# A change to a kernel

A Trainium2 kernel in raw Bass. Each change is traced through the code before it is run; then its result is given, and at the end why.

## The inputs

From the reference program:

~~~python
kernel_name = 'mk_macaron_d1_jaxref_r4_aebc8a'
_drawn_inputs = setup_inputs
def setup_inputs(seed: int=0):
    np.random.seed(seed)
    _w = jnp.asarray
    def _L0_attn_setup():
        import jax, jax.numpy as jnp
        import numpy as np
        NUM_HEADS = 16
        LN_EPS = 1e-05
        FEAT_EPS = 0.0001
        key = jax.random.key(seed)
        ks = jax.random.split(key, 4)
        B, L, D = (2, 512, 256)
        scale = 0.02
        return {'x': jax.random.normal(ks[0], (B, L, D), dtype=jnp.float32), 'Wqkv': jax.random.normal(ks[1], (3 * D, D), dtype=jnp.float32) * scale, 'bqkv': jnp.zeros((3 * D,), dtype=jnp.float32), 'Wout': jax.random.normal(ks[2], (D, D), dtype=jnp.float32) * scale, 'bout': jnp.zeros((D,), dtype=jnp.float32), 'gamma': jnp.ones((D,), dtype=jnp.float32), 'beta': jnp.zeros((D,), dtype=jnp.float32)}
    _L0_attn_in = _L0_attn_setup()
    def _L0_ffn_setup():
        import jax, jax.numpy as jnp
        import numpy as np
        BLOCK = 16
        _GRID = jnp.array([0.0, 0.5, 1.0, 1.5, 2.0, 3.0, 4.0, 6.0], dtype=jnp.float32)
        _MID = jnp.array([0.25, 0.75, 1.25, 1.75, 2.5, 3.5, 5.0], dtype=jnp.float32)
        def fp4_quant_dequant(x):
            shape = x.shape
            xb = x.reshape(shape[:-1] + (shape[-1] // BLOCK, BLOCK))
            scale = jnp.max(jnp.abs(xb), axis=-1, keepdims=True) / 6.0
            scale = jnp.maximum(scale, jnp.float32(1e-12))
            xn = xb / scale
            idx = jnp.searchsorted(_MID, jnp.abs(xn))
            q = _GRID[idx] * jnp.sign(xn) * scale
            return q.reshape(shape)
        def fp4_linear(x, w):
            xq = fp4_quant_dequant(x)
            wq = fp4_quant_dequant(w)
            return jnp.einsum('bsk,nk->bsn', xq, wq)
        key = jax.random.key(seed)
        k1, k2, k3, k4 = jax.random.split(key, 4)
        H, I = (256, 704)
        x = jax.random.normal(k1, (4, 1024, H), dtype=jnp.float32)
        w_gate = jax.random.normal(k2, (I, H), dtype=jnp.float32) * 0.02
        w_up = jax.random.normal(k3, (I, H), dtype=jnp.float32) * 0.02
        w_down = jax.random.normal(k4, (H, I), dtype=jnp.float32) * 0.02
        return {'x': x, 'w_gate': w_gate, 'w_up': w_up, 'w_down': w_down}
    _L0_ffn_in = _L0_ffn_setup()
    _d = {'L0_attn_x': _L0_attn_in['x'], 'L0_attn_Wqkv': _L0_attn_in['Wqkv'], 'L0_attn_bqkv': _L0_attn_in['bqkv'], 'L0_attn_Wout': _L0_attn_in['Wout'], 'L0_attn_bout': _L0_attn_in['bout'], 'L0_attn_gamma': _L0_attn_in['gamma'], 'L0_attn_beta': _L0_attn_in['beta'], 'L0_ffn_w_gate': _L0_ffn_in['w_gate'], 'L0_ffn_w_up': _L0_ffn_in['w_up'], 'L0_ffn_w_down': _L0_ffn_in['w_down']}
    _x0 = _d['L0_attn_x']
    _d['L0_attn_x'] = jax.random.normal(jax.random.fold_in(jax.random.key(seed), 1), (16, 1024, 256), dtype=_x0.dtype)
    del _x0
    return _d
def setup_inputs(seed=0):
    import zlib
    import numpy as np
    out = dict(_drawn_inputs(seed))
    spreads = {'L0_attn_bqkv': (0.0, 0.1),
     'L0_attn_bout': (0.0, 0.1),
     'L0_attn_gamma': (1.0, 0.2),
     'L0_attn_beta': (0.0, 0.1)}
    factors = {'L0_ffn_w_gate': 3.281, 'L0_ffn_w_up': 3.259, 'L0_ffn_w_down': 3.286}
    for name, (base, spread) in spreads.items():
        noise = np.random.default_rng([zlib.crc32(name.encode()), seed]).standard_normal(out[name].shape)
        drawn = base * np.exp(spread * noise) if base else spread * noise
        out[name] = jnp.asarray(drawn.astype(out[name].dtype))
    for name, factor in factors.items():
        out[name] = (out[name] * factor).astype(out[name].dtype)
    return out
~~~

## The kernel

This version passes the check below. Parts that the changes do not touch are left out, as marked.

~~~python
from contextlib import ExitStack
from dataclasses import dataclass
from typing import Callable
import math
import concourse.bass as bass
from concourse import mybir
F32 = mybir.dt.float32
F16 = mybir.dt.float16
BF16 = mybir.dt.bfloat16
I16 = mybir.dt.int16
I32 = mybir.dt.int32
ALU = mybir.AluOpType
ACT = mybir.ActivationFunctionType
AXX = mybir.AxisListType.X
RMAX = bass.bass_isa.ReduceOp.max
P = 128
D = 256
DC = D // P
INNER = 704
SUB = P // 2
BLK = 16
XB = D // BLK
HB = INNER // BLK
HEADS, E = 16, 16
LN_EPS = 1e-5
FEAT_EPS = 1e-4
MIN_SCALE = 1e-12
EXP_MASK = 0x7F800000
HALF_MIN = 2.0 ** -14
TO_CODE = 1.5 * 2.0 ** 32
RPOW2_BITS = float((2 * 127 + 14) << 23)
WS = 2.0 ** 13
HL = 2 * INNER
HLC = HL // P
HIC = -(-INNER // P)
GU_SLICES = [(0, 512), (512, 1024), (1024, 2 * INNER)]
def blocks(ap):
    return ap.rearrange("p (b k) -> p b k", k=BLK)
def over_block(ap, n):
    return ap.unsqueeze(2).to_broadcast([ap.shape[0], n, BLK])
def column(ap, t):
    return ap[:, bass.ds(t, 1)]
def valid(t, n):
    return not isinstance(t, int) or 0 <= t < n
TURN = 8
ATTN_TURN = 4
def in_order(eng, step, first, end):
    for i in range(first, end):
        step(eng, i, i % 2)
def in_turns(eng, step, first, end, turn):
    with eng.Fori(first, end - turn + 1, turn) as i:
        for k in range(turn):
            step(eng, i + k, (first + k) % 2)
FIRST, DEPTH = 12, 6
def stages(eng, N, ffn_0, attn, ffn_1, ffn_ahead=6):
    first, ahead = FIRST, 4
    def loop_end(n_ahead, begin, turn):
        return begin + (N - n_ahead - begin) // turn * turn
# ... lines 59 to 72 left out
def macaron(nc, x, wqkv, bqkv, wout, bout, gamma, beta, wg, wu, wd, out):
    B, L, _ = x.shape
    N = B * L // P
    CH = L // P
    x_t = x.rearrange("b (c p) d -> (b c) p d", p=P)
    out_t = out.rearrange("b (c p) d -> (b c) p d", p=P)
    with ExitStack() as whole:
        def sem(name):
            return whole.enter_context(nc.semaphore(name))
        def sbuf(name, shape, dt=F32, scope=whole):
            return scope.enter_context(nc.sbuf_tensor(name, shape, dt))
# ... lines 84 to 95 left out
        A = attention_constants(sbuf, N)
        area = (nc.sbuf_base + 31) // 32 * 32
        sbuf("stage_area", [P, (nc.sbuf_usable_end - nc.sbuf_base) // 4 - 16])
        def at(name, offset, shape, dt=F32):
            return nc.alloc_sbuf_tensor_at(name, shape, dt, offset=area + offset)
# ... lines 101 to 265 left out
def prepare_ffn(nc, sem, scratch, wg, wu, wd, wgu_hi, wgu_lo, wd_hi, wd_lo, unscale, ident, ident16, minus_half, eps, minus_one, offsets):
    COLS = DC * INNER
    NB = COLS // BLK
    RT = INNER // SUB
    GATE_UP, DOWN = (0, 1), 2
    PREPARED = 9
    with ExitStack() as scope:
        names = ("gate", "up", "down")
        taken = 0
        def sb(shape, dt=F32):
            nonlocal taken
            cols = math.prod(shape[1:]) * (1 if dt == F32 else 0.5)
            first, taken = taken, taken + -(-int(cols) // 8) * 8
            part = scratch[0:shape[0], first:first + int(cols)]
            return part if dt == F32 else part.bitcast(dt)
        raw = [sb([P, COLS]) for _ in names]
        scale, inv = [[sb([P, NB]) for _ in names] for _ in range(2)]
# ... lines 283 to 292 left out
        first_tile = scope.enter_context(nc.psum_tensor("ps_first_tile", [P, 3, 512]))
        ps = scope.enter_context(nc.psum_tensor("ps_prep", [P, 5, 1024], F16))
# ... lines 295 to 303 left out
        def load_gate_up(sp):
            for w, src in zip(GATE_UP, (wg, wu)):
                for kc in range(DC):
                    sp.dma_start(raw[w][kc * SUB:(kc + 1) * SUB].rearrange("p (t k) -> p t k", t=RT),
                                 src[:, kc * P:(kc + 1) * P].rearrange("(t p) k -> p t k", p=SUB)).then_inc(loaded[w], 16)
        def load_down(sp):
            sp.dma_start(raw[DOWN].rearrange("p (t k) -> p t k", t=DC), wd.rearrange("(t p) k -> p t k", p=P)).then_inc(loaded[DOWN], 16)
# ... lines 311 to 328 left out
        def mark(ins):
            nonlocal n_step
            n_step += 1
            ins.then_inc(step, 1)
        def then(dve, ins):
            mark(ins)
            dve.wait_ge(step, n_step)
        def scales(dve, w):
            if w == 0:
                dve.wait_ge(zeroed, PREPARED)
                dve.wait_ge(ident_done, 4)
            dve.wait_ge(loaded[w], 16 if w == DOWN else 16 * DC)
            then(dve, nc.vector.tensor_reduce(inv[w], blocks(raw[w]), AXX, ALU.max, apply_absolute_value=True))
            nc.vector.tensor_reduce(top[w // DOWN][:, w:w + 1], inv[w], AXX, ALU.max).then_inc(top_ready, 1)
            then(dve, nc.vector.tensor_scalar(scale[w], inv[w], 1.0 / (6.0 * HALF_MIN), MIN_SCALE / HALF_MIN, ALU.mult, ALU.max))
            nc.vector.reciprocal(inv[w], scale[w]).then_inc(inv_ready, 1)
        def quotients(pool, w):
            pool.wait_ge(inv_ready, w + 1)
            nc.gpsimd.tensor_tensor(blocks(raw[w]), blocks(raw[w]), over_block(inv[w], NB), ALU.mult).then_inc(y_ready, 1)
        def tops(dve, n):
            dve.wait_ge(top_turned, n + 1)
            most = gtop[:, n:n + 1]
            then(dve, nc.vector.tensor_reduce(most, ps_tops[n][0], AXX, ALU.max))
            then(dve, nc.vector.tensor_scalar(most, most, 1e-30, None, ALU.max))
            then(dve, nc.vector.tensor_scalar(most.bitcast(I32), most.bitcast(I32), EXP_MASK, None, ALU.bitwise_and))
            nc.vector.tensor_scalar(diag[n], ident[:, 0:4], most, None, ALU.mult).then_inc(diag_ready, 1)
        def powers(dve, first, end):
            at = slice(first, end)
            dve.wait_ge(pow_ready, first // DOWN + 1)
            then(dve, nc.vector.tensor_copy(pow2[:, at], ps_tops[first // DOWN][1][:, at]))
            then(dve, nc.vector.reciprocal(up2[:, at], pow2[:, at]))
            mark(nc.vector.tensor_scalar(up2[:, at], up2[:, at], WS, None, ALU.mult))
            if first == DOWN:
                then(dve, nc.vector.tensor_scalar(unscale[:, at], pow2[:, at], 1.0 / WS, 0.5 * HALF_MIN, ALU.mult, ALU.mult))
            else:
                then(dve, nc.vector.tensor_scalar(unscale[:, at], pow2[:, at], 1.0 / WS, None, ALU.mult))
        def values(dve, w):
            dve.wait_ge(odd_ready, w + 1)
            mark(nc.vector.tensor_scalar(q[w].bitcast(I16), odd[w].bitcast(I16), TO_CODE, TO_CODE, ALU.add, ALU.subtract))
            then(dve, nc.vector.tensor_scalar(scale[w], scale[w], up2[:, w:w + 1], None, ALU.mult))
            nc.vector.tensor_tensor(blocks(raw[w]), blocks(q[w]), over_block(scale[w], NB), ALU.mult).then_inc(val_ready, 1)
        def by_chunk(w):
            return raw[w].rearrange("p (c h) -> p c h", c=DC) if w == DOWN else raw[w]
        def upper(act, w):
            act.wait_ge(val_ready, w + 1)
            if w == DOWN:
                nc.scalar.activation(hi_down[:, :, 0:INNER], by_chunk(w), ACT.Copy)
                nc.scalar.activation(hi_down[:, :, INNER:], by_chunk(w)[:, :, 0:SUB], ACT.Copy).then_inc(hi_ready, 1)
            else:
                nc.scalar.activation(hi[w], raw[w], ACT.Copy).then_inc(hi_ready, 1)
        def lower(dve, w):
            dve.wait_ge(val_ready, w + 1)
            dve.wait_ge(hi_ready, w + 1)
            if w == DOWN:
                nc.vector.tensor_tensor(lo_down[:, :, 0:INNER], by_chunk(w), hi_down[:, :, 0:INNER], ALU.subtract).then_inc(lo_ready[w], 1)
            else:
                nc.vector.tensor_tensor(lo[w], raw[w], hi[w], ALU.subtract).then_inc(lo_ready[w], 1)
# ... lines 386 to 392 left out
        def turn_tops(pe, n):
            if n == 0:
                pe.wait_ge(ident_done, 4)
            pe.wait_ge(top_ready, DOWN + n)
            nc.tensor.transpose(ps_tops[n][0], top[n], ident[:]).then_inc(top_turned, 1)
        def all_powers(pe, n):
            pe.wait_ge(diag_ready, n + 1)
            nc.tensor.matmul(ps_tops[n][1], ones, diag[n], start=True, stop=True).then_inc(pow_ready, 1)
# ... lines 401 to 414 left out
        def turn_hi(sp):
            sp.wait_ge(hi_ready, DOWN + 1)
            for t in range(DC):
                at = slice(t * P, (t + 1) * P)
                sp.dma_start_transpose(wd_hi[:, 0:HIC, at], hi_down[:, t, :]).then_inc(turned, 16)
                sp.dma_start_transpose(wd_hi[:, HIC:HLC, at], hi_down[:, t, SUB:INNER]).then_inc(turned, 16)
        def turn_lo(sp):
            sp.wait_ge(lo_ready[DOWN], 1)
            for t in range(DC):
                sp.dma_start_transpose(wd_lo[:, :, t * P:(t + 1) * P], lo_down[:, t, :]).then_inc(turned, 16)
        def down_turned(eng):
            eng.wait_ge(turned, 3 * DC * 16)
        def rounds(act, w):
            if w == 0:
                act.wait_ge(zeroed, PREPARED)
            act.wait_ge(y_ready, w + 1)
            nc.scalar.activation(quarter[w], raw[w], ACT.Identity, bias=offsets[:, 0:1], scale=4.0 / HALF_MIN).then_inc(quarter_ready, 1)
            act.wait_ge(quarter_ready, w + 1)
            nc.scalar.activation(odd[w], quarter[w], ACT.Identity, bias=offsets[:, 1:2], scale=HALF_MIN / 4.0).then_inc(odd_ready, 1)
        def from_bank(s):
            return ps[:, s % 3, 0:len(sets[s][2]) * P].rearrange("p (t c j) -> p c t j", c=DC, j=SUB)
        def copies_hi(act):
            for s in range(4):
                act.wait_ge(set_turned, s + 1)
                nc.scalar.activation(sets[s][3], from_bank(s), ACT.Copy).then_inc(hi_copied, 1)
        def copies_lo(dve):
            for s in range(4, 8):
                dve.wait_ge(set_turned, s + 1)
                nc.vector.tensor_copy(sets[s][3], from_bank(s)).then_inc(lo_copied, 1)
        def drained(eng):
            eng.wait_ge(hi_copied, 4)
            eng.wait_ge(lo_copied, 4)
# ... lines 447 to 449 left out
FFN_SEMS = ("added", "neg_mean", "var", "var_eps", "rstd", "shift", "xn", "x_scale_hi", "x_scale_lo", "x_split", "turn", "xT_even", "xT_odd",
            "gate_done", "up_done", "silu", "h", "h_scale_hi", "h_unscale", "h_scale_lo", "h_split", "hT_even", "hT_odd",
            "down_done", "h_top", "h_pow2", "h_rpow2", "amax", "scale", "inv", "y", "quarter", "odd", "q")
X_AHEAD = 4
W = INNER + D
def ffn_places(**first):
    places, at = {}, 45696
    for name, size in (("h_unscale", 512), ("neg_mean", 4), ("var", 4), ("rstd", 4), ("shift", 4), ("scale", 4 * (W // BLK)), ("h_scale_hi", 2 * HB), ("h_scale_lo", 4 * HB), ("h_top", 4), ("h_pow2", 4), ("h_rpow2", 4)):
        size = -(-size // 32) * 32
        if name in ("h_unscale", "h_top"):
            places[name], at = at, at + size
        else:
            places[name], at = (at, at + size), at + 2 * size
    return places | first
FFN_PLACES = (ffn_places(hT=(0, 2816), h_hl=(5632, 8448), q=(11264, 13184), hx=(15104, 18944), y=22784, quarter=26624, odd=28544, silu=30464, xT=(33280, 34304),
# ... lines 465 to 467 left out
def ffn(nc, S, T, at, N, half, x_sb, x_t, out_t, wgu_hi, wgu_lo, wd_hi, wd_lo, unscale, minus_half, eps, minus_one, offsets,
        x_loaded, attn_added, stored):
    base, round_base = half * N, half * (N + X_AHEAD)
    with ExitStack() as scope:
        place = FFN_PLACES[half]
        def sb(name, shape, dt=F32):
            return at(f"ffn{half}_{name}", place[name], shape, dt)
        def pair(name, shape, dt=F32):
            return [at(f"ffn{half}_{name}{j}", place[name][j], shape, dt) for j in range(2)]
        def psum(name, shape, dt=F32):
            return scope.enter_context(nc.psum_tensor(f"ffn{half}_{name}", shape, dt))
# ... lines 479 to 483 left out
        scale = pair("scale", [P, W // BLK])
# ... lines 485 to 506 left out
        def ready(eng, name, t, k=1, per=1):
            eng.wait_ge(S[name], (t + base) * per + k)
        def freed(eng, name, t, bufs, per=1):
            before = t + base - bufs + 1
            if not (isinstance(before, int) and before <= 0):
                eng.wait_ge(S[name], before * per)
        def turned(eng, name, t, par):
            eng.wait_ge(S[name + ("_even", "_odd")[par]], (t + base - par) * 8 + 16)
        def turned_before(eng, name, t, par):
            if not (isinstance(t + base, int) and t + base < 2):
                turned(eng, name, t - 2, par)
        def round_ready(eng, name, r):
            eng.wait_ge(S[name], r + X_AHEAD + round_base + 1)
        def round_freed(eng, name, r, bufs):
            before = r + X_AHEAD + round_base - bufs + 1
            if not (isinstance(before, int) and before <= 0):
                eng.wait_ge(S[name], before)
        def in_round(r):
            if not valid(r, N) and not valid(r + X_AHEAD, N):
                return None
            return slice(0 if valid(r, N) else INNER, W if valid(r + X_AHEAD, N) else INNER)
        def blocks_in(cols):
            return slice(cols.start // BLK, cols.stop // BLK)
        def load(sp, t):
            if not (isinstance(t, int) and t == 0):
                sp.wait_ge(x_loaded, t * 16)
                sp.sem_inc(S["turn"], 1)
            sp.dma_start(x_sb[:, t, :], x_t[t]).then_inc(x_loaded, 16)
# ... lines 535 to 555 left out
        def vector_step(dve, i, par):
# ... lines 557 to 580 left out
                nc.vector.tensor_scalar(scale[par][:, at], amax[:, at], 1.0 / (6.0 * HALF_MIN), MIN_SCALE / HALF_MIN, ALU.mult, ALU.max).then_inc(S["scale"], 1)
            if valid(ta, N):
                ready(dve, "down_done", ta)
                ready(dve, "h_unscale", ta)
                nc.vector.scalar_tensor_tensor(x_sb[:, ta, :], ps_down[:, 0:D], column(h_unscale, ta), x_sb[:, ta, :], ALU.mult, ALU.add).then_inc(S["added"], 1)
            if front:
                round_ready(dve, "scale", i)
                nc.vector.reciprocal(inv[:, at], scale[par][:, at]).then_inc(S["inv"], 1)
            if valid(tx, N):
                freed(dve, "x_split", tx, 2)
                nc.vector.tensor_scalar(x_scale_hi[par][:], amax[:, HB:], 1.0 / (6.0 * HALF_MIN), MIN_SCALE / HALF_MIN, ALU.mult, ALU.max).then_inc(S["x_scale_hi"], 1)
            if valid(th, N):
                nc.vector.tensor_reduce(h_top[:], scale[par][:, 0:HB], AXX, ALU.max).then_inc(S["h_top"], 1)
            if back:
                round_ready(dve, "odd", i - 1)
                if valid(th - 1, N):
                    freed(dve, "h_split", th - 1, 2)
                if valid(tx - 1, N):
                    freed(dve, "x_split", tx - 1, 2)
                nc.vector.tensor_scalar(q[oth][:, back].bitcast(I16), odd[:, back].bitcast(I16), TO_CODE, TO_CODE, ALU.add, ALU.subtract).then_inc(S["q"], 1)
            if valid(th, N):
                ready(dve, "h_top", th)
# ... lines 603 to 608 left out
            if valid(th, N):
                ready(dve, "h_pow2", th)
                nc.vector.tensor_scalar(h_rpow2[par][:].bitcast(I32), h_pow2[par][:].bitcast(I32), -1.0, RPOW2_BITS, ALU.mult, ALU.add).then_inc(S["h_rpow2"], 1)
        def gpsimd_step(pool, i, par):
            th, tx, ts = i - 2, i + 2, i + 5
            oth = 1 - par
            if valid(ts, N):
                ready(pool, "var", ts)
                freed(pool, "xn", ts, 2)
                nc.gpsimd.tensor_tensor(rstd[oth][:], var[oth][:], eps[:], ALU.add).then_inc(S["var_eps"], 1)
            if valid(tx, N):
                round_ready(pool, "q", i - 2)
# ... lines 621 to 632 left out
            if valid(th, N):
# ... lines 634 to 636 left out
                nc.gpsimd.tensor_tensor(blocks(h_hl[par][:, 0:INNER]), blocks(q[par][:, 0:INNER]), over_block(h_scale_hi[par][:], HB), ALU.mult)
                nc.gpsimd.tensor_tensor(blocks(h_hl[par][:, INNER:]), blocks(q[par][:, 0:INNER]), over_block(h_scale_lo[par][:], HB), ALU.mult).then_inc(S["h_split"], 1)
        def scalar_step(act, i, par):
            oth = 1 - par
            tg, ts, tm, tn = i, i - 1, i + 6, i + 5
            back = in_round(i - 1)
            if valid(tg, N):
                ready(act, "gate_done", tg)
                freed(act, "h", tg, 1)
                nc.scalar.activation(silu[:], ps_gu[par][:, 0:INNER], ACT.Silu, scale=unscale[:, 0:1]).then_inc(S["silu"], 1)
            if back:
                round_ready(act, "y", i - 1)
                round_freed(act, "odd", i - 1, 1)
                nc.scalar.activation(quarter[:, back], y[:, back], ACT.Identity, bias=offsets[:, 0:1], scale=4.0 / HALF_MIN).then_inc(S["quarter"], 1)
            if valid(tm, N):
                if half == 1 and isinstance(tm, int) and tm == 0:
# ... lines 653 to 658 left out
                freed(act, "shift", tm, 2)
                nc.scalar.activation(scaled_x[:], x_sb[:, tm, :], ACT.Copy, scale=-1.0 / (16.0 * D), accum_out=neg_mean[par][:]).then_inc(S["neg_mean"], 1)
            if valid(tm, N):
                ready(act, "neg_mean", tm)
                freed(act, "var_eps", tm, 2)
            if valid(ts, N):
                ready(act, "h_rpow2", ts)
                freed(act, "h_split", ts, 2)
                nc.scalar.activation(h_scale_hi[oth][:], scale[oth][:, 0:HB], ACT.Copy, scale=h_rpow2[oth][:]).then_inc(S["h_scale_hi"], 1)
                nc.scalar.activation(column(h_unscale, ts), h_pow2[oth][:], ACT.Copy, scale=unscale[:, 2:3]).then_inc(S["h_unscale"], 1)
            if valid(tm, N):
                nc.scalar.activation(squares[par][:], x_sb[:, tm, :], ACT.Square, bias=neg_mean[par][:], scale=1.0 / 16.0, accum_out=var[par][:]).then_inc(S["var"], 1)
            if valid(tn, N):
                if half == 1 and isinstance(tn, int) and tn < 2:
# ... lines 673 to 676 left out
            if back:
                round_ready(act, "quarter", i - 1)
                round_freed(act, "q", i - 1, 1)
                if half == 1 and isinstance(i, int) and i == 1 - X_AHEAD:
                    act.wait_ge(T["num_done"], N)
                nc.scalar.activation(odd[:, back], quarter[:, back], ACT.Identity, bias=offsets[:, 1:2], scale=HALF_MIN / 4.0).then_inc(S["odd"], 1)
            if valid(tn, N):
                nc.scalar.activation(hx[oth][:, INNER:], x_sb[:, tn, :], ACT.Identity, bias=shift[oth][:], scale=rstd[oth][:]).then_inc(S["xn"], 1)
        def tensor_step(pe, i, par):
            tg, td = i, i - 4
            if valid(tg, N):
# ... lines 688 to 694 left out
                for s, (a, b) in enumerate(GU_SLICES):
                    for n, (c, w, k) in enumerate(terms):
                        last = nc.tensor.matmul(ps_gu[par][:, a:b], xT[par][:, c, :], w[:, k, a:b], start=(n == 0), stop=(n == len(terms) - 1))
                    if s == 1:
                        last.then_inc(S["gate_done"], 1)
                last.then_inc(S["up_done"], 1)
            if valid(td, N):
                if half == 1 and isinstance(td, int) and td == 0:
# ... lines 703 to 706 left out
                for n, (c, w) in enumerate(terms):
                    last = nc.tensor.matmul(ps_down[:, 0:D], hT[par][:, c, :], w[:, c, :], start=(n == 0), stop=(n == len(terms) - 1))
                last.then_inc(S["down_done"], 1)
        return Programs(sync_step, vector_step, gpsimd_step, scalar_step, tensor_step)
ATTN_SEMS = ("sums", "stats", "var", "rstd", "shift", "xn", "x_hi", "x_split", "turn", "xT_even", "xT_odd", "qk_done", "relu", "exp", "feat", "k_even", "k_odd",
# ... lines 712 to 714 left out
PAIRS = P // (2 * E)
VW = E + 1
QT = 3 * DC
# ... lines 718 to 737 left out
def attention_constants(sbuf, N):
    def sb(name, shape, dt=F32):
        return sbuf("attn_" + name, shape, dt)
    return Constants(sb("w_hi", [P, QT + DC, DC, P], F16), sb("w_lo", [P, QT + DC, DC, P], F16), sb("unscale", [P, 2]), sb("o_scale", [P, 3]), sb("one", [P, 1]),
                     sb("rows", [P, 3, D]), sb("causal", [P, SUB]), sb("diag", [P, DC, 2 * PAIRS]), sb("even", [P, 1]), sb("odd", [P, 1]),
                     sb("of_pair", [P, 2]), sb("of_pair_eps", [P, 2]), sb("eps2", [P, 2]), sb("own", [P, DC, PAIRS]), sb("ones3", [P, P], BF16), sb("bout3", [P, D], BF16),
                     sb("feat_eps", [P, 1]), sb("keep", [P, N]))
ATTN_PLACES = {"o": 8352, "oT": (1024, 2048), "o_hl": (9376, 4096), "mid": (5632, 6176), "before": (6720, 7264), "first": 7808, "second": 11264, "k_nat": 12352, "zg": 13376,
# ... lines 746 to 749 left out
def attention(nc, S, at, N, x_sb, A, ident, minus_half, eps, F, attn_added, set_up):
    unscale, o_scale, one, rows, causal, diag, even, odd, of_pair, of_pair_eps, eps2, own, ones3, bout3, feat_eps, keep = (
        A.unscale, A.o_scale, A.one, A.rows, A.causal, A.diag, A.even, A.odd, A.of_pair, A.of_pair_eps, A.eps2, A.own, A.ones3, A.bout3, A.feat_eps, A.keep)
    with ExitStack() as scope:
        def sb(name, shape, dt=F32):
            return at("attn_" + name, ATTN_PLACES[name], shape, dt)
        def pair(name, shape, dt=F32):
            return [at(f"attn_{name}{j}", ATTN_PLACES[name][j], shape, dt) for j in range(2)]
        def psum(name, shape, dt=F32):
            return scope.enter_context(nc.psum_tensor("attn_" + name, shape, dt))
# ... lines 760 to 766 left out
        expo = pair("expo", [P, 2 * DC, P])
# ... lines 768 to 770 left out
        k_nat = sb("k_nat", [P, D])
        v_nat = pair("v_nat", [P, 2, HEADS // 2, VW])
        v_eo = pair("v_eo", [P, 2, 2, HEADS // 2, VW])
# ... lines 774 to 776 left out
        before = pair("before", [P, DC, PAIRS, VW])
        den, rden = sb("den", [P, HEADS]), sb("rden", [P, HEADS])
# ... lines 779 to 789 left out
        def ready(eng, name, t, k=1, per=1):
            eng.wait_ge(S[name], t * per + k)
        def freed(eng, name, t, bufs, per=1):
            before = t - bufs + 1
            if not (isinstance(before, int) and before <= 0):
                eng.wait_ge(S[name], before * per)
        def last_turned(eng, name):
            eng.wait_ge(F[name], N * 8)
        def half(s):
            return slice(s * SUB, (s + 1) * SUB)
        def quarter(u):
            return slice(u * SUB // 2, (u + 1) * SUB // 2)
        ps_kT, ps_v = ps_kT_first[:, 0:D], ps_v_second[:, 0:D]
        WIDE = DC * PAIRS * VW
        num = ps_num[:, :, 0:WIDE].rearrange("p g (h w) -> p g h w", w=VW)
        def half_state(s):
            return (ps_kT_first, ps_v_second)[s][:, D:D + WIDE]
        def by_head(ap):
            return ap.rearrange("p c k w -> p (c k) w")
        def own_head():
            return own[:].rearrange("p c k -> p (c k)").unsqueeze(2).to_broadcast([P, DC * PAIRS, VW])
        def placed(eng, t, par):
            eng.wait_ge(S[("v_eo_even", "v_eo_odd")[par]], (t - par) * 16 + 32)
        def turned(eng, name, t, par):
            eng.wait_ge(S[name + ("_even", "_odd")[par]], (t - par) * 8 + 16)
        def turned_before(eng, name, t, par):
            if not (isinstance(t, int) and t < 2):
                turned(eng, name, t - 2, par)
        def sync_step(sp, i, par):
            tx, tv, to, oth = i + 3, i + 1, i - 1, 1 - par
            even_odd = ("_even", "_odd")[oth]
            if valid(tv, N):
# ... lines 822 to 825 left out
                for a in range(2):
                    sp.dma_start(v_eo[oth][half(a), 1 - a, a], v_nat[oth][half(1 - a), a]).then_inc(S["v_eo" + even_odd], 16)
            if valid(to, N):
                ready(sp, "o_split", to)
# ... lines 830 to 839 left out
        def vector_step(dve, i, par):
# ... lines 841 to 866 left out
                nc.vector.bn_aggr(mv[oth][:, 2:4], z_bn6[:]).then_inc(S["z_stats"], 1)
            if valid(ts, N):
                nc.vector.bn_aggr(mv[par][:, 0:2], bn6[:]).then_inc(S["stats"], 1)
            if valid(ta, N):
                ready(dve, "x_beta", ta)
                dve.wait_ge(S["rstd"], ta + 7)
                ready(dve, "z_gamma", ta)
                nc.vector.scalar_tensor_tensor(x_sb[:, ta, :], zg[:], rstd[par][:, 1:2], x_sb[:, ta, :], ALU.mult, ALU.add).then_inc(attn_added, 1)
            if valid(i, N) and not (isinstance(i, int) and i == 0):
                ready(dve, "mid", tm)
                ready(dve, "kv_second", tm)
                freed(dve, "num_done", i, 2)
                nc.vector.scalar_tensor_tensor(by_head(before[par][:]), by_head(mid[oth][:]), column(keep, i), by_head(second[:]), ALU.mult, ALU.add).then_inc(S["before"], 1)
            if valid(tz, N):
                ready(dve, "z_stats", tz)
                if valid(ta, N):
                    dve.wait_ge(attn_added, ta + 1)
                nc.vector.scalar_tensor_tensor(zg[:], ps_z[:, 0:D], mv[oth][:, 2:3], rows[:, 1, :], ALU.subtract, ALU.mult).then_inc(S["z_gamma"], 1)
            if valid(tf, N):
                ready(dve, "exp", tf)
                nc.vector.scalar_tensor_tensor(expo[oth][:], ps_qk[:], unscale[:, 0:1], expo[oth][:], ALU.mult, ALU.max).then_inc(S["feat"], 1)
            if valid(tm, N):
                ready(dve, "num_done", tm)
                nc.vector.tensor_scalar(den[:].rearrange("p (g h) -> p g h", g=2), num[:, :, :, E], 4.0 * FEAT_EPS, o_scale[:, 2:3], ALU.add, ALU.mult).then_inc(S["den"], 1)
            if valid(tm, N):
                ready(dve, "den", tm)
                nc.vector.reciprocal(rden[:], den[:]).then_inc(S["rden"], 1)
            if valid(tm, N):
                ready(dve, "rden", tm)
                freed(dve, "o_split", tm, 1)
                if isinstance(tm, int) and tm == 0:
                    last_turned(dve, "hT_odd")
                nc.vector.tensor_tensor(o[:].rearrange("p (g h e) -> p g h e", g=2, e=E), num[:, :, :, 0:E],
                                        rden[:].rearrange("p (g h) -> p g h", g=2).unsqueeze(3).to_broadcast([P, 2, HEADS // 2, E]), ALU.mult).then_inc(S["o_ready"], 1)
            if valid(i, N) and not (isinstance(i, int) and i == N - 1):
                ready(dve, "kv_done", i)
                freed(dve, "before", i, 1)
                nc.vector.scalar_tensor_tensor(by_head(second[:]), half_state(1).rearrange("p (h w) -> p h w", w=VW), column(keep, i + 1), own_head(), ALU.mult, ALU.mult).then_inc(S["kv_second"], 1)
            if valid(i, N):
                ready(dve, "kv_done", i)
                freed(dve, "mid", i, 1)
                if isinstance(i, int) and i == 0:
                    last_turned(dve, "hT_even")
                nc.vector.tensor_tensor(by_head(first[:]), half_state(0).rearrange("p (h w) -> p h w", w=VW), own_head(), ALU.mult).then_inc(S["kv_first"], 1)
        def gpsimd_step(pool, i, par):
            oth = 1 - par
            tn, tx, tm, to, tb, tz = i + 3, i + 2, i - 1, i - 2, i - 3, i - 3
            if isinstance(i, int) and i == -1:
                pool.wait_ge(F["q"], N + X_AHEAD)
                for j in range(2):
                    nc.gpsimd.memset(v_nat[j][:], 1.0).then_inc(set_up, 1)
                    nc.gpsimd.memset(v_eo[j][:], 0.0).then_inc(set_up, 1)
            if isinstance(i, int) and i == 1:
                last_turned(pool, "hT_even")
# ... lines 921 to 927 left out
            if valid(i, N):
# ... lines 929 to 931 left out
                k = expo[par][:, DC:2 * DC, :].rearrange("p c (s t) -> p c s t", s=2)
                nc.gpsimd.tensor_scalar(k_eo[par][:, :, :, 0, :], k, FEAT_EPS, even[:], ALU.add, ALU.mult).then_inc(S["k_even"], 1)
                nc.gpsimd.tensor_scalar(k_eo[par][:, :, :, 1, :], k, FEAT_EPS, odd[:], ALU.add, ALU.mult).then_inc(S["k_odd"], 1)
            if valid(to, N):
                ready(pool, "o_hi", to)
                nc.gpsimd.tensor_tensor(o_hl[par][:, D:], o[:], o_hl[par][:, 0:D], ALU.subtract).then_inc(S["o_split"], 1)
            if valid(tm, N):
# ... lines 939 to 941 left out
                freed(pool, "num_done", tm, 2)
                nc.gpsimd.tensor_tensor(by_head(mid[oth][:]), by_head(before[oth][:]), by_head(first[:]), ALU.add).then_inc(S["mid"], 1)
            if valid(tx, N):
                ready(pool, "x_hi", tx)
# ... lines 946 to 954 left out
            if valid(tn, N) or valid(tz, N):
                nc.gpsimd.tensor_tensor(rstd[oth][:, both], mv[oth][:].rearrange("p (s two) -> p s two", two=2)[:, both, 1], eps2[:, both], ALU.add).then_inc(S["var"], 1)
                pool.wait_ge(S["var"], i + 4)
                nc.gpsimd.tensor_tensor(rstd[oth][:, both], rstd[oth][:, both], minus_half[:, both], ALU.pow).then_inc(S["rstd"], 1)
# ... lines 959 to 962 left out
            if valid(tb, N):
                nc.gpsimd.tensor_tensor(x_sb[:, tb, :], x_sb[:, tb, :], rows[:, 2, :], ALU.add).then_inc(S["x_beta"], 1)
        def scalar_step(act, i, par):
            oth = 1 - par
            tn, tf, to = i + 3, i + 1, i - 2
            if valid(to, N):
                ready(act, "o_ready", to)
                turned_before(act, "oT", to, par)
                nc.scalar.activation(o_hl[par][:, 0:D], o[:], ACT.Copy).then_inc(S["o_hi"], 1)
            if valid(i, N):
                ready(act, "feat", i)
                freed(act, "num_done", i, 2)
                nc.scalar.activation(q_feat[par][:], expo[par][:, 0:DC, :], ACT.Identity, bias=feat_eps[:]).then_inc(S["q_feat"], 1)
                for j in range(2):
                    last = nc.scalar.activation(q_rows[par][:, :, j, :], expo[par][:, 0:DC, :], ACT.Identity, bias=of_pair_eps[:, j:j + 1], scale=of_pair[:, j:j + 1])
                last.then_inc(S["q_rows"], 1)
            if valid(tf, N):
                if isinstance(tf, int) and tf == 0:
                    act.wait_ge(S["consts"], CONSTS)
                    act.wait_ge(F["q"], N + X_AHEAD)
                ready(act, "qk_done", tf)
                freed(act, "q_feat", tf, 2)
                freed(act, "q_rows", tf, 2)
                freed(act, "k_odd", tf, 2)
                freed(act, "kT_done", tf, 2)
                nc.scalar.activation(expo[oth][:], ps_qk[:], ACT.Relu, bias=one[:], scale=unscale[:, 1:2]).then_inc(S["relu"], 1)
                if isinstance(tf, int) and tf == 0:
                    act.wait_ge(set_up, 4)
                ready(act, "v_done", tf)
                freed(act, "kv_done", tf, 2)
                if not (isinstance(tf, int) and tf < 2):
                    placed(act, tf - 2, oth)
                nc.scalar.activation(v_nat[oth][:].rearrange("p a j w -> p (a j) w")[:, :, 0:E], blocks(ps_v), ACT.Copy, scale=unscale[:, 0:1]).then_inc(S["v_nat"], 1)
                ready(act, "relu", tf)
                nc.scalar.activation(expo[oth][:], expo[oth][:], ACT.Exp, scale=-1.0).then_inc(S["exp"], 1)
            if valid(i, N):
                ready(act, "kT_done", i)
                freed(act, "kv_done", i, 1)
                if isinstance(i, int) and i == 0:
                    act.wait_ge(F["h_split"], N)
                nc.scalar.activation(k_nat[:], ps_kT, ACT.Identity, bias=feat_eps[:]).then_inc(S["k_nat"], 1)
            if valid(tf, N):
                ready(act, "v_nat", tf)
                freed(act, "num_done", tf, 2)
                for a in range(2):
                    last = nc.scalar.activation(v_eo[oth][half(a), a, a], v_nat[oth][half(a), a], ACT.Copy)
                last.then_inc(S["v_own"], 1)
            if valid(tn, N):
                ready(act, "shift", tn)
                freed(act, "x_split", tn, 1)
                nc.scalar.activation(xn[:], x_sb[:, tn, :], ACT.Identity, bias=shift[oth][:], scale=rstd[oth][:, 0:1]).then_inc(S["xn"], 1)
            if valid(tn, N):
                ready(act, "xn", tn)
                turned_before(act, "xT", tn, oth)
                nc.scalar.activation(x_hl[oth][:, 0:D - 1], xn[:, 0:D - 1], ACT.Copy).then_inc(S["x_hi"], 1)
        def three_terms(aT):
            return [(aT[:, c], w, c % DC) for c, w in [(c, A.w_hi) for c in range(2 * DC)] + [(c, A.w_lo) for c in range(DC)]]
        def tensor_step(pe, i, par):
            oth = 1 - par
            tf, tn, to = i + 1, i - 1, i - 2
            if valid(tf, N):
                if isinstance(tf, int) and tf == 0:
                    pe.wait_ge(S["consts"], CONSTS)
                    pe.wait_ge(S["w_turned"], 64)
                    pe.wait_ge(F["h"], N)
                turned(pe, "xT", tf, oth)
                freed(pe, "feat", tf, 1)
                terms = three_terms(xT[oth])
                for col in range(2 * DC):
                    for n, (aT, w, k) in enumerate(terms):
                        last = nc.tensor.matmul(ps_qk[:, col, :], w[:, col, k], aT, start=(n == 0), stop=(n == len(terms) - 1))
                last.then_inc(S["qk_done"], 1)
            if valid(i, N):
                if not valid(tf, N):
                    ready(pe, "feat", i)
                freed(pe, "kv_first", i, 1)
                for c in range(DC):
                    last = nc.tensor.transpose(ps_kT[:, c * P:(c + 1) * P], expo[par][:, DC + c, :], ident[:])
                last.then_inc(S["kT_done"], 1)
            if valid(tf, N):
                for n, (aT, w, k) in enumerate(terms):
                    last = nc.tensor.matmul(ps_v.rearrange("p (t m) -> p t m", t=DC), aT, w[:, 2 * DC:QT, k], start=(n == 0), stop=(n == len(terms) - 1))
                last.then_inc(S["v_done"], 1)
            if valid(tn, N):
                if isinstance(tn, int) and tn == 0:
                    pe.wait_ge(F["y"], N + X_AHEAD)
                placed(pe, tn, oth)
                ready(pe, "mid", tn)
            if valid(i, N):
                if not valid(tn, N):
                    ready(pe, "k_odd", i)
                ready(pe, "q_rows", i)
            if valid(tn, N):
                ready(pe, "masked", tn)
                for c in range(DC):
                    for r in range(PAIRS):
                        for u in range(4):
                            s, m = u // 2, u % 2
                            h = c * PAIRS + r % 2 * 2
                            nc.tensor.matmul(num[quarter(u), r // 2, h:h + 2, :], scores[:, r // 2, c, s, r % 2, quarter(m)], v_eo[oth][:, s, :, c * PAIRS + r, :],
                                             start=(c == 0 and r % 2 == 0), stop=False, skip_group_check=True)
                for c in range(DC):
                    for s, st in enumerate((before, mid)):
                        for g in range(2):
                            last = nc.tensor.matmul(num[half(s), g, c * PAIRS:(c + 1) * PAIRS, :], q_feat[oth][half(g), c, half(s)], st[oth][half(g), c],
                                                    start=False, stop=True, skip_group_check=True)
                last.then_inc(S["num_done"], 1)
            if valid(i, N):
                for c in range(DC):
                    for s in range(2):
                        for a in range(2):
                            for g in range(2):
                                last = nc.tensor.matmul(ps_sc[half(a), g, c, s], k_eo[par][half(g), c, s, a], q_rows[par][half(g), c, :, half(s)], start=True, stop=True)
                last.then_inc(S["scores_done"], 1)
            if valid(i, N):
                ready(pe, "k_nat", i)
                pe.sem_inc(S["turn"], 1)
                for c in range(DC):
                    for g in range(2):
                        for s in range(2):
                            j = c * PAIRS + g * 2
                            own_v = v_nat[par][half(s), :, j:j + 2, :].rearrange("p a j w -> p j a w")
                            last = nc.tensor.matmul(half_state(s)[half(g), c * PAIRS * VW:(c + 1) * PAIRS * VW].rearrange("p (j a w) -> p j a w", a=2, w=VW),
                                                    k_nat[half(s), c * P + g * SUB:c * P + (g + 1) * SUB], own_v, start=True, stop=True)
                last.then_inc(S["kv_done"], 1)
            if valid(to, N):
                if isinstance(to, int) and to == 0:
                    pe.wait_ge(F["added"], N)
                turned(pe, "oT", to, par)
                freed(pe, "z_gamma", to, 1)
                nc.tensor.matmul(ps_z[:, 0:D], ones3[:], bout3[:], start=True, stop=False)
                terms = three_terms(oT[par])
                for n, (aT, w, k) in enumerate(terms):
                    last = nc.tensor.matmul(ps_z[:, 0:D].rearrange("p (t m) -> p t m", t=DC), aT, w[:, QT:, k], start=False, stop=(n == len(terms) - 1))
                last.then_inc(S["proj_done"], 1)
        return Programs(sync_step, vector_step, gpsimd_step, scalar_step, tensor_step)
CONSTS = 14
def prepare_attention(nc, sem, S, scratch, CH, wqkv, bqkv, wout, bout, gamma, beta, ident, top, all_powers_at, A):
    unscale, o_scale, rows, diag, of_pair, eps2, bout3, keep = A.unscale, A.o_scale, A.rows, A.diag, A.of_pair, A.eps2, A.bout3, A.keep
    taken = 0
    def sb(shape, dt=F32):
        nonlocal taken
        cols = math.prod(shape[1:]) * (1 if dt == F32 else 0.5)
        first, taken = taken, taken + -(-int(cols) // 8) * 8
        part = scratch[0:shape[0], first:first + int(cols)]
        return part if dt == F32 else part.bitcast(dt)
# ... lines 1109 to 1123 left out
    LOADS = 5 + 2 * DC + 2 * (HEADS // 2)
    parts = (slice(0, QT * D), slice(QT * D, (QT + DC) * D))
    def load(sp):
        sp.dma_start(raw[:, 0:2 * DC, :], wqkv[0:2 * D].rearrange("(t p) k -> p t k", p=P)).then_inc(loaded, 16)
        for n in range(DC):
            for g in range(2):
                sp.dma_start(raw[:, QT + n, g * P:(g + 1) * P].rearrange("p (c m) -> p c m", c=DC),
                             wout[n * P:(n + 1) * P].rearrange("p (c g m) -> p g c m", c=DC, g=2)[:, g]).then_inc(loaded, 16)
        sp.dma_start(bias_in[:, 0:2 * DC], bqkv[0:2 * D].rearrange("(t p) -> p t", p=P), allow_slow_non_contiguous=True).then_inc(loaded, 16)
    def load_v(sp, first, end):
        for j in range(first, end):
            pair_of = slice(2 * D + j * 2 * E, 2 * D + (j + 1) * 2 * E)
            sp.dma_start(raw[j * E:(j + 1) * E, 2 * DC:QT, :], wqkv[pair_of].rearrange("(a e) k -> e a k", a=2)).then_inc(loaded, 16)
            sp.dma_start(bias_in[j * E:(j + 1) * E, 2 * DC:QT], bqkv[pair_of].rearrange("(a e) -> e a", a=2), allow_slow_non_contiguous=True).then_inc(loaded, 16)
    def load_rows(sp):
        for j, v in enumerate((bout, gamma, beta)):
            sp.dma_start(rows[:, j, :], v.unsqueeze(0).to_broadcast([P, D])).then_inc(loaded, 16)
    def turn(sp, k):
        sp.wait_ge(split, 2)
        part, dst = ((hi, A.w_hi), (lo, A.w_lo))[k % 2]
        n = (QT + DC) // 2
        at = slice(k // 2 * n, (k // 2 + 1) * n)
        sp.dma_start_transpose(dst[:, at].rearrange("p t c m -> p (t c) m"), part[:, at.start * D:at.stop * D]).then_inc(S["w_turned"], 16)
    def turned(sp):
        sp.wait_ge(S["w_turned"], 64)
    def gpsimd(pool):
        nc.gpsimd.memset(causal_all, 1.0).then_inc(filled, 1)
        nc.gpsimd.memset(diag[:], 1.0).then_inc(filled, 1)
        nc.gpsimd.memset(keep[:], 1.0).then_inc(filled, 1)
        nc.gpsimd.memset(A.feat_eps[:], FEAT_EPS).then_inc(done, 1)
        nc.gpsimd.memset(A.ones3[:], 1.0).then_inc(done, 1)
        nc.gpsimd.memset(bout3[:], 0.0).then_inc(zero_rows, 1)
# ... lines 1156 to 1166 left out
    def masks(act):
        act.wait_ge(causal_ready, 1)
        for a in range(2):
            at = slice(a * SUB, (a + 1) * SUB)
            nc.scalar.activation(A.causal[at], causal_all[at, at], ACT.Copy).then_inc(done, 1)
    def centre(pool):
        pool.wait_ge(loaded, 16 * LOADS)
        nc.gpsimd.tensor_tensor(raw[:, 0:QT, 0:D - 1], raw[:, 0:QT, 0:D - 1], raw[:, 0:QT, D - 1:D].to_broadcast([P, QT, D - 1]), ALU.subtract).then_inc(centred, 1)
        pool.wait_ge(centred, 1)
        nc.gpsimd.tensor_scalar(raw[:, 0:2 * DC, D - 1], bias_in[:, 0:2 * DC], 1.0, None, ALU.add).then_inc(with_bias, 1)
        nc.gpsimd.tensor_scalar(raw[:, 2 * DC:QT, D - 1], bias_in[:, 2 * DC:QT], 0.0, None, ALU.add).then_inc(with_bias, 1)
    n_step = 0
    def mark(ins):
        nonlocal n_step
        n_step += 1
        ins.then_inc(step, 1)
    def then(dve, ins):
        mark(ins)
        dve.wait_ge(step, n_step)
    def tops(dve):
        dve.wait_ge(diag_ready, 1)
        nc.vector.tensor_reduce(A.even[:], diag[:].rearrange("p c (j a) -> p c a j", a=2)[:, 0, 0, :], AXX, ALU.max).then_inc(even_ready, 1)
        nc.vector.tensor_reduce(in_pair, diag[:, 0, :].rearrange("p (j a) -> p j a", a=2), AXX, ALU.max).then_inc(pair_ready, 1)
        nc.vector.tensor_tensor(A.own[:], diag[:, :, 0:PAIRS], diag[:, :, PAIRS:], ALU.add).then_inc(done, 1)
        dve.wait_ge(with_bias, 2)
        for w, at in enumerate(parts):
            last = nc.vector.tensor_reduce(top[:, w:w + 1], raw_all[:, at], AXX, ALU.max, apply_absolute_value=True)
        last.then_inc(top_ready, 1)
        dve.wait_ge(even_ready, 1)
        nc.vector.tensor_scalar(A.odd[:], A.even[:], -1.0, 1.0, ALU.mult, ALU.add).then_inc(done, 1)
        dve.wait_ge(pair_ready, 1)
        then(dve, nc.vector.tensor_tensor(of_pair[:], in_pair[:, 0:2], in_pair[:, 2:4], ALU.add))
        nc.vector.tensor_scalar(A.of_pair_eps[:], of_pair[:], FEAT_EPS, None, ALU.mult).then_inc(done, 1)
    def tops_made(pe):
        pe.wait_ge(top_ready, 1)
    def take_powers(dve):
        mark(nc.vector.tensor_copy(pow2, all_powers_at[:, 0:2]))
    def powers(dve):
# ... lines 1205 to 1211 left out
        nc.vector.tensor_scalar(unscale[:, 1:2], pow2[:, 0:1], -1.0 / WS, None, ALU.mult).then_inc(done, 1)
        nc.vector.tensor_scalar(o_scale[:, 0:1], o_up, WS, None, ALU.mult).then_inc(done, 1)
        dve.wait_ge(step, n_step)
        nc.vector.tensor_copy(o_scale[:, 2:3], o_down).then_inc(done, 1)
        then(dve, nc.vector.tensor_scalar(o_scale[:, 1:2], pow2[:, 1:2], 1.0 / WS, o_down, ALU.mult, ALU.mult))
        nc.vector.reciprocal(z_up, o_scale[:, 1:2]).then_inc(z_up_ready, 1)
    def upper(act):
        act.wait_ge(scaled, 1)
        for w, at in enumerate(parts):
            nc.scalar.activation(raw_all[:, at], raw_all[:, at], ACT.Copy, scale=up2[:, w:w + 1]).then_inc(in_units, 1)
            act.wait_ge(in_units, w + 1)
            nc.scalar.activation(hi[:, at], raw_all[:, at], ACT.Copy).then_inc(hi_ready, 1)
    def lower(pool):
        for w, at in enumerate(parts):
            pool.wait_ge(hi_ready, w + 1)
            nc.gpsimd.tensor_tensor(lo[:, at], raw_all[:, at], hi[:, at], ALU.subtract).then_inc(split, 1)
    def bias(dve, k):
        if k == 0:
            dve.wait_ge(z_up_ready, 1)
# ... lines 1231 to 1243 left out
        if k == 7:
            dve.wait_ge(zero_rows, 1)
            dve.wait_ge(step, n_step)
            nc.vector.scalar_tensor_tensor(bout3[0:3, :], spare, ident[0:3, 2:3], rest, ALU.mult, ALU.add).then_inc(done, 1)
        if k == 8:
            nc.vector.tensor_scalar(eps2[:, 1:2], z_up, LN_EPS, z_up, ALU.mult, ALU.mult).then_inc(done, 1)
    return AttentionWeights(load, load_v, load_rows, gpsimd, masks, centre, tops, tops_made, take_powers, powers, upper, lower, bias, turn, turned)
_INS = ["L0_attn_x", "L0_attn_Wqkv", "L0_attn_bqkv", "L0_attn_Wout", "L0_attn_bout", "L0_attn_gamma", "L0_attn_beta",
        "L0_ffn_w_gate", "L0_ffn_w_up", "L0_ffn_w_down"]
def kernel(**inputs):
# ... lines 1254 to 1259 left out
    for name in _INS:
        a = _np.ascontiguousarray(inputs[name])
        arrays[f"in_{name}"] = a
        args.append(nc.dram_tensor(f"in_{name}", a.shape, _mybir.dt.from_np(a.dtype), kind="ExternalInput").ap())
    shape = arrays["in_L0_attn_x"].shape
    args.append(nc.dram_tensor("out", shape, _mybir.dt.float32, kind="ExternalOutput").ap())
# ... lines 1266 to 1269 left out
~~~

## The check

Each version is built for the chip and then run in the instruction-level simulator with its race detector on. The run must end, and the outputs must be finite and agree with the reference within bounds. A version can fail by a data race, a semaphore race, a deadlock, NaN or inf, wrong values, a read of memory that it has not written, or a refusal by the build. The simulator fills memory that was never written with NaN and refuses most reads of bytes that still belong to an earlier tile.

## Change 1, to the kernel above

~~~diff
--- before.py
+++ after.py
@@ -882,12 +882,12 @@
                 if valid(ta, N):
                     dve.wait_ge(attn_added, ta + 1)
                 nc.vector.scalar_tensor_tensor(zg[:], ps_z[:, 0:D], mv[oth][:, 2:3], rows[:, 1, :], ALU.subtract, ALU.mult).then_inc(S["z_gamma"], 1)
+            if valid(tm, N):
+                ready(dve, "num_done", tm)
+                nc.vector.tensor_scalar(den[:].rearrange("p (g h) -> p g h", g=2), num[:, :, :, E], 4.0 * FEAT_EPS, o_scale[:, 2:3], ALU.add, ALU.mult).then_inc(S["den"], 1)
             if valid(tf, N):
                 ready(dve, "exp", tf)
                 nc.vector.scalar_tensor_tensor(expo[oth][:], ps_qk[:], unscale[:, 0:1], expo[oth][:], ALU.mult, ALU.max).then_inc(S["feat"], 1)
-            if valid(tm, N):
-                ready(dve, "num_done", tm)
-                nc.vector.tensor_scalar(den[:].rearrange("p (g h) -> p g h", g=2), num[:, :, :, E], 4.0 * FEAT_EPS, o_scale[:, 2:3], ALU.add, ALU.mult).then_inc(S["den"], 1)
             if valid(tm, N):
                 ready(dve, "den", tm)
                 nc.vector.reciprocal(rden[:], den[:]).then_inc(S["rden"], 1)
@@ -986,6 +986,15 @@
                 freed(act, "k_odd", tf, 2)
                 freed(act, "kT_done", tf, 2)
                 nc.scalar.activation(expo[oth][:], ps_qk[:], ACT.Relu, bias=one[:], scale=unscale[:, 1:2]).then_inc(S["relu"], 1)
+            if valid(i, N):
+                ready(act, "kT_done", i)
+                freed(act, "kv_done", i, 1)
+                if isinstance(i, int) and i == 0:
+                    act.wait_ge(F["h_split"], N)
+                nc.scalar.activation(k_nat[:], ps_kT, ACT.Identity, bias=feat_eps[:]).then_inc(S["k_nat"], 1)
+            if valid(tf, N):
+                ready(act, "relu", tf)
+                nc.scalar.activation(expo[oth][:], expo[oth][:], ACT.Exp, scale=-1.0).then_inc(S["exp"], 1)
                 if isinstance(tf, int) and tf == 0:
                     act.wait_ge(set_up, 4)
                 ready(act, "v_done", tf)
@@ -993,24 +1002,16 @@
                 if not (isinstance(tf, int) and tf < 2):
                     placed(act, tf - 2, oth)
                 nc.scalar.activation(v_nat[oth][:].rearrange("p a j w -> p (a j) w")[:, :, 0:E], blocks(ps_v), ACT.Copy, scale=unscale[:, 0:1]).then_inc(S["v_nat"], 1)
-                ready(act, "relu", tf)
-                nc.scalar.activation(expo[oth][:], expo[oth][:], ACT.Exp, scale=-1.0).then_inc(S["exp"], 1)
-            if valid(i, N):
-                ready(act, "kT_done", i)
-                freed(act, "kv_done", i, 1)
-                if isinstance(i, int) and i == 0:
-                    act.wait_ge(F["h_split"], N)
-                nc.scalar.activation(k_nat[:], ps_kT, ACT.Identity, bias=feat_eps[:]).then_inc(S["k_nat"], 1)
             if valid(tf, N):
                 ready(act, "v_nat", tf)
                 freed(act, "num_done", tf, 2)
-                for a in range(2):
-                    last = nc.scalar.activation(v_eo[oth][half(a), a, a], v_nat[oth][half(a), a], ACT.Copy)
-                last.then_inc(S["v_own"], 1)
+                nc.scalar.activation(v_eo[oth][half(0), 0, 0], v_nat[oth][half(0), 0], ACT.Copy)
             if valid(tn, N):
                 ready(act, "shift", tn)
                 freed(act, "x_split", tn, 1)
                 nc.scalar.activation(xn[:], x_sb[:, tn, :], ACT.Identity, bias=shift[oth][:], scale=rstd[oth][:, 0:1]).then_inc(S["xn"], 1)
+            if valid(tf, N):
+                nc.scalar.activation(v_eo[oth][half(1), 1, 1], v_nat[oth][half(1), 1], ACT.Copy).then_inc(S["v_own"], 1)
             if valid(tn, N):
                 ready(act, "xn", tn)
                 turned_before(act, "xT", tn, oth)
@@ -1040,6 +1041,8 @@
                     last = nc.tensor.transpose(ps_kT[:, c * P:(c + 1) * P], expo[par][:, DC + c, :], ident[:])
                 last.then_inc(S["kT_done"], 1)
             if valid(tf, N):
+                if isinstance(i, int) and i == 0:
+                    ready(pe, "v_nat", i)
                 for n, (aT, w, k) in enumerate(terms):
                     last = nc.tensor.matmul(ps_v.rearrange("p (t m) -> p t m", t=DC), aT, w[:, 2 * DC:QT, k], start=(n == 0), stop=(n == len(terms) - 1))
                 last.then_inc(S["v_done"], 1)
@@ -1075,7 +1078,10 @@
                                 last = nc.tensor.matmul(ps_sc[half(a), g, c, s], k_eo[par][half(g), c, s, a], q_rows[par][half(g), c, :, half(s)], start=True, stop=True)
                 last.then_inc(S["scores_done"], 1)
             if valid(i, N):
-                ready(pe, "k_nat", i)
+                if valid(tf, N):
+                    ready(pe, "v_nat", tf)
+                else:
+                    ready(pe, "k_nat", i)
                 pe.sem_inc(S["turn"], 1)
                 for c in range(DC):
                     for g in range(2):
~~~

### Trace

1. Hunks, in order.
 - DVE `vector_step`: the `den` block (`num_done` wait, read of `num` in PSUM, write of `den`) moves ahead of the `feat` block.
 - ACT `scalar_step`: `k_nat(i)` moves up to just after `relu(tf)`, and `exp(tf)` moves ahead of the `v_nat(tf)` block.
 - ACT: the `v_eo` own copies are split. Half 0 stays, and half 1 with `v_own` goes after `xn(tn)`.
 - PE: a new wait at i=0, `ready(pe, "v_nat", i)`, before the `ps_v` matmuls.
 - PE: before `kv(i)`, the wait on `k_nat(i)` becomes `v_nat(tf)` while tf is valid, otherwise still `k_nat(i)`.

2. `ps_v` write after read. `v_nat(t)` reads `ps_v`, and PE overwrites it with tile t+1 at step t. The old protection was indirect: `exp(t)` followed `v_nat(t)`, and `k_nat(t-1)` did too.
 - Step -1: PE writes tile 0. No earlier reader exists.
 - Step 0: PE writes tile 1. `kv(-1)` does not exist, so nothing else waits for `v_nat(0)`, and `feat(0)` no longer implies it. The new line `ready(pe, "v_nat", i)` waits for v_nat >= 1.
 - Step 5: PE writes tile 6. At step 4, `ready(pe, "v_nat", tf)` with tf=5 waited for v_nat >= 6, which is tile 5.
 - Step 127 (B*L/P = 16*1024/128 = 128 tiles): tf=128 is invalid, so there is no write.
 Every write has a direct wait.

3. `k_nat` read by PE. With i=5, PE waits for v_nat >= 7, the tile 6 increment. In ACT step 5 the order is relu(6), k_nat(5), exp(6), v_nat(6). The Trainium skill's PSUM page calls ScalarE's queue strict FIFO and says engine-attached updates fire on completion, so `k_nat(5)` is finished when `v_nat(6)` counts. At i=127 the else branch waits for `k_nat` >= 128. The overwrite of `k_nat` still has `freed(act, "kv_done", i, 1)`, and the next `ps_kT` transposes follow this PE wait, so both directions hold.

4. Is a PSUM bank shared between PE and ACT or DVE? `half_state(1)` is `ps_v_second[:, D:...]`, beside `ps_v`. `kv(i)` writing there could meet `v_nat(i+1)` reading columns 0:256 of the same bank. PE's wait is exactly `v_nat(tf)`, so the read is over. `half_state(0)` shares with `ps_kT`, whose reader `k_nat(i)` is also over by step 3. DVE reads both states only after `kv_done(i)`. PE's next transposes wait `freed(pe, "kv_first", i, 1)`, and `kv_first` follows `kv_second` on DVE, so `ps_v(tf)` cannot meet `kv_second(i-1)`. No two-engine access to either bank is left open.

5. Does the new ACT order form a cycle? `k_nat(i)` needs `kT_done(i)`, which PE produces after qk(tf), with waits on feat(i) and kv_first(i-1). Neither needs exp(tf).
 - At i=0, PE order is qk(1), kT(0), wait v_nat(0), ps_v(1). `v_nat(0)` belongs to ACT step -1 and needs v_done(0) (PE step -1) and set_up >= 4 (pool step -1, two memsets of `v_nat` and two of `v_eo`).
 - At i=5, v_nat(6) needs v_done(6) from PE earlier in step 5, kv_done >= 5 (kv(4)), and `placed` for tile 4, whose copies come from sync step 3.
 Then kv(5) can go.

6. First-trip wait `F["h_split"], N` now precedes exp(1), so feat(1) on DVE waits for it as well. Could the last `h_split` need feat(1)? ACT had already waited `F["q"], N + X_AHEAD` before relu(0), so DVE's FFN `q` rounds are complete. The ACT scale work of FFN tile 127 precedes that tile's `odd`, hence `q`. The remaining pool work can at most sit behind attention step 0, which needs feat(0), from exp(0) in ACT step -1. `stages` is not fully printed, so the exact interleave is not visible, but no printed dependency reaches feat(1).

7. DVE `den(tm)` ahead of `feat(tf)`. `tm` is assigned in left-out lines of `vector_step`, and its use of `mid[oth]` beside `before[par]` puts it at i-1. At i=5, den(4) waits num_done >= 5. PE's num(4) in step 5 needs placed(4), mid(4), q_rows(5) and masked(4), all behind qk(6), kT(5) and ps_v(6).
 - q_rows(5) needs feat(5), from DVE step 4. qk(6) also asks only for feat >= 6, which is feat(5).
 - `masked` reads PSUM scores, so GPSIMD cannot make it. Attention's `scalar_step` is printed whole without it, and the printed part of `vector_step` lacks it, so it lies in the unseen earlier lines of the DVE step, ahead of den.
 - mid(4) needs first(4) and before(4), both from DVE step 4.
 feat(6) is not among the requirements. The first trip, i=1, repeats this with num(0) and feat(1).

8. Waits carried to `den` at tile 0. It used to follow the wait for exp(2), which carried F["h_split"] through `k_nat(0)`. Now num_done(0) carries it: PE step 1 follows kv(0), which waited for v_nat(1), which follows `k_nat(0)` on ACT. The `hT_odd` wait stays in front of `o`. Nothing is lost there.

9. `exp(tf)` before `v_nat(tf)`: `ready(act, "relu", tf)` travels with it, and `expo[oth]` is not the `expo[par]` that PE transposes at that step. `v_nat` keeps the set_up, v_done, kv_done and `placed` waits. Any follower of feat that silently needed v_nat must be PE (step 2), DVE (step 4) or sync. Sync's wait for the `v_eo` copies is in left-out lines.

10. Split own copies. Both follow `ready(act, "v_nat", tf)` and `freed(act, "num_done", tf, 2)`. The one `v_own` increment per tile is on the second copy, so counts stay equal. PE num(4) at step 5 waits q_rows(5), an ACT step 5 instruction, while v_own(4) was in ACT step 3. num(127) comes after q_rows(127), while v_own(127) was in step 126. For a cycle, xn(i+3) would have to need v_own(i+1). Its printed inputs are shift(i+3) and x_split(i+2), from pool step i and older tiles; left-out pool lines do not show anything newer. The halves 0:64 and 64:128 are the same operands as the old loop.

11. Forecast. The riskiest new exposure is `ps_v` being overwritten at tile 1 once feat(0) no longer implies v_nat(0), and it is closed by `ready(pe, "v_nat", i)` at i=0, with `ready(pe, "v_nat", tf)` for later tiles. The moved den and k_nat waits reach only older tiles. What stays uncertain is the unseen sync waits and `stages`. The version is expected to pass.

Verdict before the run: it passes the check (chance of passing: 88 in 100).

### Result

The version passed the check. It also gave the right result on a Trainium2 chip.

## Why change 1 passed

A near version failed with a data race:

~~~text
PsumBankConflict: PSUM bank conflict (core 0): PE WRITE(attn_ps_v_second) and the earlier Activation READ(attn_ps_v_second) both use PSUM bank 4, partitions 0-31, and nothing orders them: the earlier instruction is Activation instruction #1059 and engine PE is only synchronized with Activation instructions through #1058.
Prior Instruction I-7629 : ACT Activation wait:S[attn_v_done]>=1 out=[dt.float32@attn_v_nat0_156_set:[[272, 128], [17, 16], [1, 16]]] in=[dt.float32@attn_ps_v_second_set:[[512, 128], [1, 256]], 0, dt.float32@attn_unscale_set:[[2, 128], [1, 1]], 0] func=ActivationFunctionType.Copy  update:S[attn_v_nat]++1
[cut]
~~~

From that version to this one:

~~~diff
--- before.py
+++ after.py
@@ -1042,4 +1042,6 @@
                 last.then_inc(S["kT_done"], 1)
             if valid(tf, N):
+                if isinstance(i, int) and i == 0:
+                    ready(pe, "v_nat", i)
                 for n, (aT, w, k) in enumerate(terms):
                     last = nc.tensor.matmul(ps_v.rearrange("p (t m) -> p t m", t=DC), aT, w[:, 2 * DC:QT, k], start=(n == 0), stop=(n == len(terms) - 1))
~~~

PE overwrites `ps_v` for tile 1 at step 0 while ACT may still be reading tile 0. In the kernel before change 1, `exp(0)` stood after `v_nat(0)` on ACT, so PE's `freed(pe, "feat", tf, 1)`, met through DVE's `ready(dve, "exp", tf)`, also covered the `v_nat(0)` read. Change 1 puts `exp` ahead of `v_nat`, so that chain ends one ACT instruction too early.

The near version differs only by lacking `ready(pe, "v_nat", i)` at i = 0. Its message fits: the unordered read is #1059, writing `attn_v_nat0` after `S[attn_v_done]>=1`, and PE is synchronized only through #1058, likely `exp(0)`, which directly precedes `v_nat(0)` in step -1. The new line waits for `v_nat` >= 1.

From tile 2 on, the previous step's `ready(pe, "v_nat", tf)` before `kv` covers the same read. Step 0 needs its own line because no `kv(-1)` exists. The rule comes from the message and the PSUM page: a TensorE write and a ScalarE read of one bank and quadrant must be ordered. That page says such a collision raises an error on the chip and returns wrong data. The near version on a chip: not run.

The trace in hindsight. The forecast was right. Step 2 decided it: it found that `feat(0)` no longer implies `v_nat(0)` and closed this with the i = 0 wait, the very line the near version lacks. One overstatement there: "Every write has a direct wait". Tile 0 has no `v_nat` wait, and needs none, having no earlier attention reader; the other 127 of 128 do. The counts 1, 6, 7 and 128 recount correctly, as do steps 3, 4 and 8 and the printed part of step 10. Step 6 (interleave in `stages`), step 7 (value of `tm`, place of `masked`), step 9 (sync's wait) and step 10 (the pool lines behind `xn`) rested on left-out lines; the passing run found no deadlock or race there, and the chip run gave the right result.

To carry over. When an engine's instructions are reordered, list each wait that covered an earlier read only because a later instruction on that engine signalled, and check each trip separately, above all the first, where the steady-state wait from the previous step does not exist.
